# A change to a kernel

A Trainium2 kernel in raw Bass for eight cores. Each change is traced through the code before it is run; then its result is given, and at the end why.

## The inputs

From the reference program:

~~~python
kernel_name = 'mk_prb_d1_jaxref_2048_4c14d1'
~~~

The reference program's inputs, by name, type and shape, before any split over the cores:

~~~text
L0_attn_hidden_states: float32 [8, 2048, 2048]
L0_attn_in_proj_w: float32 [8192, 2048]
L0_attn_conv_w: float32 [4096, 4]
L0_attn_conv_b: float32 [4096]
L0_attn_x_proj_w: float32 [160, 4096]
L0_attn_dt_proj_w: float32 [4096, 128]
L0_attn_dt_proj_b: float32 [4096]
L0_attn_A_log: float32 [4096, 16]
L0_attn_D: float32 [4096]
L0_attn_out_proj_w: float32 [2048, 4096]
L0_ffn_W_g: float32 [8192, 2048]
L0_ffn_W_u: float32 [8192, 2048]
L0_ffn_W_d: float32 [2048, 8192]
~~~

## The kernel

This version passes the check below. Parts that the changes do not touch are left out, as marked.

~~~python
import contextlib
import numpy as np
import concourse.bass as bass
import concourse.mybir as mybir
from concourse.bass_utils import run_bass_kernel_spmd
F32 = mybir.dt.float32
BF16 = mybir.dt.bfloat16
FP8 = mybir.dt.float8e4
AF = mybir.ActivationFunctionType
ALU = mybir.AluOpType
AX = mybir.AxisListType
L = 2048
# ... lines 13 to 15 left out
H = 8192
T = 512
NC = L // T
NT = 16
KD = D // 128
KDI = DI // 128
KH = H // 128
SL = 4 * KDI
G = NC * SL
MAGIC = 12582912.0
# ... lines 26 to 36 stand in the diff
def due(ph, g):
    kind, c, s0, n, items, i0 = ph
    return max(0, min(items, ((g - s0 + 1) * items) // n))
def work(g):
    return [(ph[0], ph[1], ph[5] + i) for ph in PHASES if ph[2] <= g < ph[2] + ph[3]
            for i in range(due(ph, g - 1), due(ph, g))]
# ... lines 43 to 58 stand in the diff
    return [("dt", 0, g // 4 + 2)] if g % 4 == 3 and g // 4 + 2 < NC * KDI else []
def in_end(c):
# ... lines 61 to 67 stand in the diff
    order = list(range(6))
    queue = []
    state = {"piece": 0}
    def release(item):
        kind, c, i = item
# ... lines 73 to 79 stand in the diff
            return "dlt", i + 1
        if kind == "z":
            return "ze", 4 * i + c + 1
        return "xe", c * KDI + i + 1
    def add(item, allowed):
# ... lines 85 to 90 stand in the diff
            if b in used:
                need[used[b][0]] = max(need.get(used[b][0], 0), used[b][1])
            used[b] = release(item)
# ... lines 94 to 101 stand in the diff
    for i in range(2):
        add(("dt", 0, i), range(6))
    for g in range(G):
        now = projecting(g)
        if now and now[0] not in xpw:
# ... lines 107 to 116 stand in the diff
    return QUEUE.index(item) == QUEUE.index(last) + k
_CACHE = {}
def build_program():
    nc = bass.Bass("TRN2", target_bir_lowering=False)
    def dram_in(name, shape):
        return nc.dram_tensor(name, shape, F32, kind="ExternalInput").ap()
    def dram(name, shape, dt):
        return nc.dram_tensor(name, shape, dt, kind="Internal").ap()
    xrow = dram_in("xrow", [NT, 128, D])
    xcol = dram_in("xcol", [KD, 128, L])
    win = dram_in("win", [64, 128, 2048])
    wx = dram_in("wx", [KDI, 128, 160])
    wdt = dram_in("wdt", [KDI, 128, 128])
    wo = dram_in("wo", [16, 2, 128, 2048])
# ... lines 131 to 137 left out
    outT = nc.dram_tensor("outT", [128, KD, L], F32, kind="ExternalOutput").ap()
    xnsp = dram("xnsp", [NC, 128, KD * T], BF16)
    qsp = dram("qsp", [NC, 128, KD * T], BF16)
    xsp = dram("xsp", [NC * KDI, 128, T], BF16)
    zsp = dram("zsp", [NC * KDI, 128, T], BF16)
    bcsp = dram("bcsp", [NC, 32, T], BF16)
    ygsp = dram("ygsp", [NC, 128, KDI * T], BF16)
    guf8 = dram("guf8", [KH, 128, 4096], FP8)
    dnf8 = dram("dnf8", [16, 128, 8192], FP8)
    part = dram("part", [NC, 16, 128, T], F32)
# ... lines 148 to 154 stand in the diff
        s_w = [S[f"w{i}"] for i in range(4)]
        s_wx = [S[f"wx{i}"] for i in range(6)]
        s_wdt = [S[f"wdt{i}"] for i in range(4)]
        s_xst = [S[f"xst{i}"] for i in range(3)]
        s_zst = [S[f"zst{i}"] for i in range(4)]
        s_ygl = [S[f"ygl{i}"] for i in range(4)]
        s_bt = [S[f"bt{i}"] for i in range(4)]
        s_ct = [S[f"ct{i}"] for i in range(4)]
        s_yg = [S[f"yg{i}"] for i in range(2)]
# ... lines 164 to 170 stand in the diff
            return ctx.enter_context(nc.sbuf_tensor(name, shape, dt))
        a_sb = sb("a_sb", [128, KDI, DS], F32)
        convw_sb = sb("convw_sb", [128, KDI, 4], F32)
        convb_sb = sb("convb_sb", [128, KDI], F32)
        dtb_sb = sb("dtb_sb", [128, KDI], F32)
        d_sb = sb("d_sb", [128, KDI], F32)
        hcar = sb("hcar", [128, KDI, DS], F32)
        halo = sb("halo", [128, 2, KDI, 3], F32)
        identb = sb("identb", [128, 128], BF16)
        cst = sb("cst", [128, 2], F32)
        dtlo = sb("dtlo", [128, 2, T], BF16)
        bt = sb("bt", [128, DS, T], BF16)
        ctab = sb("ctab", [128, DS, T], BF16)
        act = sb("act", [128, KD, T], BF16)
        pch = sb("pch", [128, KH, T], BF16)
        ring = sb("ring", [128, 4, 2048], BF16)
        wxr = sb("wxr", [128, 6, 160], BF16)
        wdtr = sb("wdtr", [128, 4, 128], BF16)
# ... lines 189 to 195 stand in the diff
        xcl = sb("xcl", [128, 3, T], BF16)
        zl = sb("zl", [128, 2, T], BF16)
        delta = sb("delta", [128, 2, T], BF16)
        sptmp = sb("sptmp", [128, T], F32)
        dxb = sb("dxb", [128, T], BF16)
        ygt = sb("ygt", [128, 2, T], BF16)
        tmp = sb("tmp", [128, 4, T], F32)
        pb = [ctx.enter_context(nc.psum_tensor(f"pb{i}", [128, 512], F32)) for i in range(8)]
        block = ctx.enter_context(nc.Block())
        ring8 = ring[:].rearrange("p a b -> p (a b)").bitcast(FP8).rearrange("p (a b) -> p a b", a=4)
# ... lines 206 to 209 left out
        zs = tmp[:].rearrange("p a b -> p (a b)").bitcast(BF16).rearrange("p (a b) -> p a b", b=T)
# ... lines 211 to 219 left out
        stat = lnf[:, 0:11 * NT].rearrange("p (a b) -> p a b", b=NT)
# ... lines 221 to 228 left out
        def wait_piece(e, item):
            e.wait_ge(S["piece"], FIRST[item] + PIECES[item[0]])
        def stored(e, lanes, n):
            e.wait_ge(lanes[n % len(lanes)], 16 * (n // len(lanes) + 1))
        @block.sync
        def _(e):
            for dst, src in ((a_sb, alog), (convw_sb, convw), (convb_sb, convb), (dtb_sb, dtb), (d_sb, dvec)):
                e.dma_start(out=dst[:], in_=src).then_inc(S["const"], 16)
            def load_rows(tt):
                if tt >= 8:
                    e.wait_ge(S["tq"], tt - 7)
                    e.wait_ge(S["xn"], tt - 7)
                e.dma_start(out=xr_all[:, tt % 8, :], in_=xrow[tt]).then_inc(S[f"xr{tt % 8}"], 16)
            def load_sign(n):
                if n >= 2:
                    e.wait_ge(S["sgn"], n - 1)
                src = (wgu[n // 4][:, (n % 4) * 1024:(n % 4 + 1) * 1024] if n < 256 else
                       wd[(n - 256) // 8][:, (n % 8) * 1024:(n % 8 + 1) * 1024])
                e.dma_start(out=sgf[:, n % 2, :], in_=src).then_inc(s_sld[n % 2], 16)
            def store_sign(n):
# ... lines 249 to 255 stand in the diff
                    e.dma_start(out=xnsp[c], in_=xnbuf[:].rearrange("p a b -> p (a b)")).then_inc(S["xnst"], 16)
                e.dma_start(out=qsp[c], in_=qbuf[:].rearrange("p a b -> p (a b)")).then_inc(S["qst"], 16)
            def load_xall(c):
                e.wait_ge(S["xnst"], 16 * c)
                e.wait_ge(S["xn"], NT)
                e.wait_ge(S["tq"], NT)
                e.dma_start(out=pf[:, xall[c] * T:(xall[c] + KD) * T], in_=xnsp[c]).then_inc(S[f"xa{c}"], 16)
            def store_x(n):
                e.wait_ge(S["xs"], n + 1)
                e.dma_start(out=xsp[n], in_=xcs[:, n % 3, :]).then_inc(s_xst[n % 3], 16)
# ... lines 266 to 270 left out
            def load_res(n):
                c, out, m = n // 32, (n % 32) // 16, n % 16
                if n >= 2:
                    e.wait_ge(S["evict"], n - 1)
                if m < 2 and not out:
                    e.wait_ge(S["p"], KH * (c + 1))
# ... lines 277 to 280 left out
            def store_stage(n):
                c, out, m = n // 32, (n % 32) // 16, n % 16
                e.wait_ge(S["evict"], n + 1)
                dst = outT[:, m, c * T:(c + 1) * T] if out else part[c, m]
                e.dma_start(out=dst, in_=stg[n % 2]).then_inc(s_stg[n % 2], 16)
            def tables_b(c, q):
                if c == 0:
                    e.wait_ge(S["qst"], 16 * NC)
# ... lines 289 to 293 left out
            def tables_c(c, q):
                if c == 0:
                    e.wait_ge(S["xnst"], 16 * (NC - 1))
# ... lines 297 to 310 left out
            for j in range(KDI):
# ... lines 312 to 326 left out
                if j == KDI - 1:
                    for n in range(EARLY_SIGNS):
                        load_sign(n + 2)
                        store_sign(n)
                if j >= 1:
                    store_x(j - 1)
            store_x(KDI - 1)
# ... lines 334 to 338 left out
            for g in range(G + 4):
                c, i, q = g // SL, g // 4, g % 4
                if q == 3 and 1 <= i <= NC * KDI:
                    j = i - 1
# ... lines 343 to 359 stand in the diff
                    if i >= 2:
# ... lines 361 to 374 stand in the diff
                    for qq in range(4):
                        if g == SL * cc - 4 + qq:
                            tables_b(cc, qq)
                        if g == SL * cc - 2 + qq:
                            tables_c(cc, qq)
            load_res(112)
            load_res(113)
            for m in range(16):
                store_stage(112 + m)
# ... lines 384 to 388 left out
        def _(e):
            tmpI = sptmp[:, 0:128]
            e.iota(tmpI, [[-1, 128]], base=0, channel_multiplier=1,
                   allow_small_or_imprecise_dtypes=True).then_inc(S["iota"], 1)
            def load_wdt(i):
                if i >= 4:
                    e.wait_ge(S["dtp"], i - 3)
                e.dma_start(out=wdtr[:, i % 4, :], in_=wdt[i % KDI]).then_inc(s_wdt[i % 4], 16)
            def load_wx(n):
                if n >= 6:
                    e.wait_ge(S["xp"], n - 5)
                e.dma_start(out=wxr[:, n % 6, :], in_=wx[n % KDI]).then_inc(s_wx[n % 6], 16)
            def load_wx_behind(n):
                for k in ([n - 2] if n % KDI >= 2 else []) + ([n - 1, n] if n % KDI == KDI - 1 else []):
                    load_wx(k)
            def load_w(n, src, f8=False):
                if n >= 4:
                    e.wait_ge(S["piece"], n - 3)
                dst = ring8[:, n % 4, :] if f8 else ring[:, n % 4, :]
                e.dma_start(out=dst, in_=src).then_inc(s_w[n % 4], 16)
            def load_act(kind, c):
                if kind == "xn":
                    wait_piece(e, ("gu", c - 2, KH - 1))
                    e.wait_ge(S["xnst"], 16 * c)
                    src = xnsp[c]
                else:
                    wait_piece(e, ("z", 3, 31) if c == 0 else ("in", c + 1, KDI - 1) if c < 3 else ("gu", 2, KH - 1))
                    e.wait_ge(S["qst"], 16 * (c + 1))
# ... lines 417 to 450 stand in the diff
                load_item(("x0", 0, j))
            for g in range(G):
                if g % 4 == 0 and g // 4 + 4 < NC * KDI:
                    load_wdt(g // 4 + 4)
                for item in work(g):
                    load_item(item)
                    if item[0] == "z":
                        continue
                    if follows(item, ("z", 3, 31), 4):
                        load_act("q", 0)
                    for c in range(2):
                        if follows(item, ("gu", c, KH - 1), 2):
                            load_act("xn", c + 2)
                        if follows(item, ("in", c + 2, KDI - 1), 3):
                            load_act("q", c + 1)
# ... lines 466 to 476 stand in the diff
            state = {"act": 0}
            def wait_banks(item):
                for name, value in FREED[item]:
                    e.wait_ge(S[name], value)
            def wait_w(n):
                e.wait_ge(s_w[n % 4], 16 * (n // 4 + 1))
            def transposes(tt):
                for h in range(4):
                    n = 4 * tt + h
                    if h == 0:
                        e.wait_ge(S["xn"], tt + 1)
                    if h == 2:
                        e.wait_ge(S["rq"], tt + 1)
                    if n >= 2:
                        e.wait_ge(S["te"], n - 1)
                    src = xntok if h < 2 else xqtok
                    bank = pb[6 + n % 2][:].bitcast(BF16)
# ... lines 494 to 496 left out
                    m.then_inc(S["tr"], 1)
            def project_in(item, cols):
                n = FIRST[item]
                wait_banks(item)
                wait_w(n)
                bank = pb[BANKS[item][0]][:]
                for k in range(KD):
                    m = e.matmul(bank, ring[:, n % 4, k * 128:(k + 1) * 128], cols[:, k, :],
                                 start=(k == 0), stop=(k == KD - 1))
                m.then_inc(S["zm" if item[0] == "z" and item[1] < 3 else "piece"], 1)
            def columns(c):
                return pch[:, xall[c]:xall[c] + KD, :]
            def x_proj(n):
                j = n % KDI
                if j == 0 and n > 0:
                    for name, value in XP_FREED[n // KDI]:
                        e.wait_ge(S[name], value)
                e.wait_ge(S["xs"], n + 1)
                e.wait_ge(s_wx[n % 6], 16 * (n // 6 + 1))
                e.matmul(pb[4][:], wxr[:, n % 6, 0:128], xcs[:, n % 3, :], start=(j == 0), stop=(j == KDI - 1))
                e.matmul(pb[5][0:32, :], wxr[:, n % 6, 128:160], xcs[:, n % 3, :],
                         start=(j == 0), stop=(j == KDI - 1)).then_inc(S["xp"], 1)
            def dt_proj(i):
                c = i // KDI
                item = ("dt", 0, i)
                if i % KDI == 0:
                    e.wait_ge(S["xpe"], c + 1)
                wait_banks(item)
                e.wait_ge(s_wdt[i % 4], 16 * (i // 4 + 1))
                e.matmul(pb[BANKS[item][0]][:], wdtr[:, i % 4, :], dtlo[:, c % 2, :],
                         start=True, stop=True).then_inc(S["dtp"], 1)
            def states_sum(g):
                i, q = g // 4, g % 4
                if i == 0:
                    e.wait_ge(S["te"], 4 * NT)
# ... lines 532 to 534 left out
                for s in range(4):
                    m = e.matmul(pb[6 + i % 2][:], identb[:], xb[:, g % 3, s, :],
                                 start=(q + s == 0), stop=(q == 3 and s == 3))
# ... lines 538 to 549 stand in the diff
                        e.wait_ge(S["act"], state["act"])
                    project_in(item, act if c > 1 else columns(1))
                elif kind == "gu":
# ... lines 553 to 557 left out
                    for a in range(2):
                        bank = pb[BANKS[item][a]][:]
                        for k in range(KD):
                            o = (a * KD + k) * 128
                            m = e.matmul(bank, ring8[:, n % 4, o:o + 128], act[:, k, :],
                                         start=(k == 0), stop=(k == KD - 1))
                    m.then_inc(S["piece"], 1)
                elif kind == "dn":
# ... lines 566 to 589 stand in the diff
            e.wait_ge(S["te"], 16)
            for j in range(KDI):
                project_in(("x0", 0, j), act)
# ... lines 593 to 600 left out
            for g in range(G):
# ... lines 602 to 605 left out
                for item in work(g):
                    item_work(item)
                for n in x_items(g - 3):
# ... lines 609 to 616 stand in the diff
            e.memset(cst[:, 1:2], 1e-8)
            e.memset(halo[:].rearrange("p a b c -> p (a b c)"), 0.0).then_inc(S["zero"], 1)
            e.wait_ge(S["iota"], 1)
            e.tensor_single_scalar(identb[:], sptmp[:, 0:128], 0.0, ALU.is_equal).then_inc(S["p0"], 1)
            e.wait_ge(S["aexp"], 1)
            e.tensor_scalar(a_flat, a_flat, -1.0, None, ALU.mult).then_inc(S["negA"], 1)
            cw = convw_sb[:].rearrange("p a b -> p (a b)")
            e.tensor_scalar(cw, cw, 0.5, None, ALU.mult)
            e.tensor_scalar(convb_sb[:], convb_sb[:], 0.5, None, ALU.mult).then_inc(S["half"], 1)
            def tile_stats(tt):
# ... lines 627 to 630 left out
                m.then_inc(S["bn"], 1)
                e.reduce_max(stat[:, 0, tt:tt + 1], xr, AX.X)
                e.wait_ge(S["bn"], tt + 1)
                e.bn_aggr(magg[:, tt, :], bnb[:, tt % 4, :])
                e.tensor_reduce(stat[:, 1, tt:tt + 1], xr, AX.X, ALU.min).then_inc(S["stat"], 1)
            def chain(k):
# ... lines 637 to 639 left out
                e.wait_ge(S["lnr"], 4 * k + 2)
# ... lines 641 to 648 left out
                e.wait_ge(S["lnr"], 4 * k + 4)
# ... lines 650 to 661 left out
            def quantize(tt):
                t = tln[tt % 2]
                e.wait_ge(S["tq"], tt + 1)
                e.tensor_scalar(t, t, MAGIC, MAGIC + 127.0, ALU.add, ALU.min).then_inc(S["q1"], 1)
                e.wait_ge(S["q1"], tt + 1)
                if tt > 0:
                    e.wait_ge(S["tr"], 4 * tt)
                e.tensor_scalar(xqtok, t, MAGIC - 128.0, MAGIC, ALU.max, ALU.subtract).then_inc(S["q2"], 1)
            def conv(n):
                j = n % KDI
                e.wait_ge(S["xe"], n + 1)
                for tap in range(3):
                    if tap > 0:
                        e.wait_ge(S["conv"], 3 * n + tap)
                    e.scalar_tensor_tensor(cacc[:, n % 2, :], xpre[:, n % 2, tap:tap + T],
                                           convw_sb[:, j, tap:tap + 1], cacc[:, n % 2, :],
                                           ALU.mult, ALU.add).then_inc(S["conv"], 1)
            def delta_sum(i):
                e.wait_ge(S["sp"], 3 * i + 3)
                e.tensor_tensor(delta[:, i % 2, :], delta[:, i % 2, :], sptmp[:], ALU.add).then_inc(S["da"], 1)
# ... lines 682 to 716 left out
            def gate(i):
# ... lines 718 to 721 left out
                e.scalar_tensor_tensor(y, xcl[:, i % 3, :], d_sb[:, i % KDI:i % KDI + 1], pb[6 + i % 2][:],
                                       ALU.mult, ALU.add).then_inc(S["y"], 1)
                e.wait_ge(S["y"], i + 1)
                stored(e, s_zl, i)
                e.tensor_tensor(y, y, zl[:, i % 2, :], ALU.mult).then_inc(S["gate"], 1)
            def x_mul(n):
                c = n // KDI
                e.wait_ge(S["xt"], n - KDI * X_TANH[0] + 1)
                e.wait_ge(S["xp"], n - 2)
# ... lines 731 to 733 left out
                e.scalar_tensor_tensor(xcs[:, n % 3, :], xpre[:, n % 2, 0:T], 1.0, cacc[:, n % 2, :],
                                       ALU.add, ALU.mult).then_inc(S["xs"], 1)
            def p_mul(u):
                c = u // KH
                item = ("gu", c, u % KH)
                t = tmp[:, u % 3, :]
                e.wait_ge(S["silu"], u + 1)
                if c in GU_TANH:
                    e.scalar_tensor_tensor(t, t, 1.0, pb[BANKS[item][0]][:], ALU.add, ALU.mult).then_inc(S["pt"], 1)
                    e.wait_ge(S["pt"], u + 1)
                if u == 0:
                    wait_piece(e, ("z", 3, 31))
                if u == 48:
                    wait_piece(e, ("in", 1, KDI - 1))
# ... lines 748 to 754 stand in the diff
                    stored(e, s_stg, n - 2)
                if c in GU_TANH and not out:
                    e.scalar_tensor_tensor(stg[n % 2], pb[BANKS[item][0]][:], 0.5, res[n % 2],
                                           ALU.mult, ALU.add).then_inc(S["evict"], 1)
                else:
                    e.tensor_tensor(stg[n % 2], pb[BANKS[item][0]][:], res[n % 2], ALU.add).then_inc(S["evict"], 1)
            for tt in range(4):
                tile_stats(tt)
            chain(0)
# ... lines 764 to 766 left out
            chain(1)
# ... lines 768 to 780 left out
            e.wait_ge(S["te"], 4 * NT)
            dbx(0)
            for g in range(G + 3):
                q = g % 4
                if g < G:
                    scan(g)
                if 1 <= g <= G:
                    h_c(g - 1)
                if q == 2 and g >= 6:
                    gate((g - 6) // 4)
                if q == 1 and g // 4 + 1 < NC * KDI:
                    delta_sum(g // 4 + 1)
                if q == 3 and g // 4 + 1 < NC * KDI:
                    dx(g // 4 + 1)
# ... lines 795 to 810 stand in the diff
                add_residual(112 + m)
        @block.scalar
# ... lines 813 to 821 stand in the diff
                e.wait_ge(S["stat"], 4 * k + 4)
                e.activation(st(6, k), var, AF.Ln, bias=eps5).then_inc(ln, 1)
                e.wait_ge(ln, 4 * k + 1)
                e.activation(st(2, k), st(6, k), AF.Exp, scale=-0.5).then_inc(ln, 1)
                e.wait_ge(S["chain"], 13 * k + 2)
# ... lines 827 to 829 left out
            def scale_rows(tt):
                e.wait_ge(S["chain"], 13 * (tt // 4) + 13)
                if tt >= 2:
                    e.wait_ge(S["q2"], tt - 1)
                e.activation(tln[tt % 2], xr_all[:, tt % 8, :], AF.Identity, scale=stt(4, tt),
                             bias=stt(8, tt)).then_inc(S["tq"], 1)
            def norm_rows(tt):
                if tt > 0:
                    e.wait_ge(S["tr"], 4 * (tt - 1) + 2)
                e.activation(xntok, xr_all[:, tt % 8, :], AF.Identity, scale=stt(2, tt),
                             bias=stt(7, tt)).then_inc(S["xn"], 1)
            def rescale(tt):
                e.wait_ge(S["q2"], tt + 1)
                e.activation(xqtok, xqtok, AF.Copy, scale=stt(5, tt)).then_inc(S["rq"], 1)
            def evict_transposed(tt):
                c, o = tt // 4, (tt % 4) * 128
                for h in range(4):
                    n = 4 * tt + h
                    e.wait_ge(S["tr"], n + 1)
                    if tt % 4 == 0 and h == 0 and c > 1:
                        e.wait_ge(S["xnst"], 16 * (c - 1))
                    if tt % 4 == 0 and h == 2 and c > 0:
                        e.wait_ge(S["qst"], 16 * c)
                    dst = qbuf if h >= 2 else (act if c == 0 else xnbuf)
                    e.activation(dst[:, (h % 2) * 8:(h % 2 + 1) * 8, o:o + 128],
                                 pb[6 + n % 2][:].bitcast(BF16).rearrange("p (a b) -> p a b", b=128),
                                 AF.Copy).then_inc(S["te"], 1)
            def evict_x(n, bank):
                c, j = n // KDI, n % KDI
                if n >= 2:
                    e.wait_ge(S["conv"], 3 * (n - 1))
                    e.wait_ge(S["xs"], n - 1)
                e.wait_ge(S["halo"], n - KDI + 1) if c > 0 else e.wait_ge(S["zero"], 1)
                e.activation(xpre[:, n % 2, 0:3], halo[:, c % 2, j, :], AF.Copy)
                e.activation(xpre[:, n % 2, 3:3 + T], bank, AF.Copy)
                e.activation(halo[:, (c + 1) % 2, j, :], bank[:, T - 3:T], AF.Copy).then_inc(S["halo"], 1)
                e.activation(cacc[:, n % 2, :], bank, AF.Identity, scale=convw_sb[:, j, 3:4],
                             bias=convb_sb[:, j:j + 1]).then_inc(S["xe"], 1)
            def silu_x(n):
                c = n // KDI
                e.wait_ge(S["conv"], 3 * n + 3)
                if c in X_TANH:
                    e.activation(xpre[:, n % 2, 0:T], cacc[:, n % 2, :], AF.Tanh).then_inc(S["xt"], 1)
                else:
                    if n >= 3:
                        e.wait_ge(S["xp"], n - 2)
                        stored(e, s_xst, n - 3)
                    if c > 0 and n % KDI < 3:
                        e.wait_ge(S["bcst"], 16 * c)
                    e.activation(xcs[:, n % 3, :], cacc[:, n % 2, :], AF.Silu, scale=2.0).then_inc(S["xs"], 1)
            def silu_z(j, c):
# ... lines 881 to 884 left out
                if j >= 2:
                    e.wait_ge(s_zst[c], 16 * (j - 1))
                e.activation(zs[:, (j % 2) * 4 + c, :], pb[BANKS[("z", c, j)][0]][:], AF.Silu).then_inc(S["ze"], 1)
            def evict_proj(c):
                if c > 0:
                    e.wait_ge(S["bcst"], 16 * c)
                e.wait_ge(S["xp"], KDI * (c + 1))
# ... lines 892 to 895 left out
                e.activation(bcs(c), pb[5][0:32, :], AF.Copy).then_inc(S["xpe"], 1)
# ... lines 897 to 924 left out
            def convert(g):
                j, q = (g // 4) % KDI, g % 4
                e.wait_ge(S["scan"], g + 1)
                e.activation(xb[:, g % 3, :, :], dA[:, g % 2, :, :], AF.Copy).then_inc(S["cvt"], 1)
                e.activation(hcar[:, j, 4 * q:4 * q + 4], dA[:, g % 2, :, T - 1], AF.Copy).then_inc(S["hcar"], 1)
            def silu_g(u):
# ... lines 931 to 933 left out
                if u % KH < 3:
                    if c == 0:
                        for cc in range(NC):
                            e.wait_ge(s_zst[cc], 16 * KDI)
                    else:
                        e.wait_ge(S["evict"], 32 * c)
# ... lines 940 to 943 left out
                if c in GU_TANH:
                    e.activation(tmp[:, u % 3, :], pb[BANKS[item][0]][:], AF.Tanh, scale=0.5).then_inc(S["silu"], 1)
                else:
                    e.activation(tmp[:, u % 3, :], pb[BANKS[item][0]][:], AF.Silu).then_inc(S["silu"], 1)
            e.wait_ge(S["const"], 80)
            e.activation(a_flat, a_flat, AF.Exp).then_inc(S["aexp"], 1)
# ... lines 950 to 978 left out
            for n in range(EARLY_SIGNS):
                sign(n)
# ... lines 981 to 984 left out
            e.wait_ge(S["negA"], 1)
            for s in range(4):
                exps(0, s)
# ... lines 988 to 993 stand in the diff
                    xi = ("in", n // KDI, n % KDI)
                    wait_piece(e, xi)
                    evict_x(n, pb[BANKS[xi][0]][:])
                for s in range(4):
                    if s == 2:
                        for n in x_items(g - 2):
                            if n // KDI in X_TANH:
# ... lines 1001 to 1008 stand in the diff
                for n in signs[2:]:
                    sign(n)
                for u in gu_units(g - 1):
                    if u // KH in GU_TANH:
                        silu_g(u)
                for n in x_items(g - 2):
                    if n // KDI not in X_TANH:
                        silu_x(n)
                for j in z_items(g - 1):
                    for cc in range(NC):
                        silu_z(j, cc)
                for u in gu_units(g - 1):
                    if u // KH not in GU_TANH:
# ... lines 1022 to 1026 left out
def kernel(L0_attn_hidden_states, L0_attn_in_proj_w, L0_attn_conv_w,
# ... lines 1028 to 1031 left out
    B = x.shape[0]
# ... lines 1033 to 1041 left out
    win = tiles(L0_attn_in_proj_w, 64, 16).reshape(64, 128, 2048)
    wx = np.ascontiguousarray(f(L0_attn_x_proj_w).T.reshape(KDI, 128, 160))
    wdt = np.ascontiguousarray(f(L0_attn_dt_proj_w).reshape(KDI, 128, 128).transpose(0, 2, 1))
    wo = np.ascontiguousarray(
# ... lines 1046 to 1069 left out
~~~

## The check

Each version is built for the chip and then run in the instruction-level simulator with its race detector on. The run must end, and the outputs must be finite and agree with the reference within bounds. A version can fail by a data race, a semaphore race, a deadlock, NaN or inf, wrong values, a read of memory that it has not written, or a refusal by the build. The simulator fills memory that was never written with NaN and refuses most reads of bytes that still belong to an earlier tile.

## Change 1, to the kernel above

~~~diff
--- before.py
+++ after.py
@@ -26,11 +26,11 @@
 N_PIECE = 384
 EARLY_SIGNS = 4
 PHASES = (
-    ("z", 0, 0, 62, 32, 0),
-    ("in", 1, 62, 36, 32, 0), ("gu", 0, 66, 32, 24, 0), ("gu", 0, 98, 34, 40, 24),
-    ("dn", 0, 132, 34, 16, 0), ("in", 2, 136, 38, 32, 0), ("out", 0, 170, 16, 16, 0), ("gu", 1, 187, 62, 64, 0),
-    ("dn", 1, 249, 36, 16, 0), ("in", 3, 254, 46, 32, 0), ("out", 1, 287, 19, 16, 0), ("gu", 2, 307, 62, 64, 0),
-    ("dn", 2, 369, 29, 16, 0), ("out", 2, 399, 16, 16, 0), ("gu", 3, 416, 62, 64, 0), ("dn", 3, 478, 30, 16, 0),
+    ("z", 0, 0, 60, 64, 0),
+    ("in", 1, 60, 40, 32, 0), ("gu", 0, 63, 37, 22, 0), ("gu", 0, 100, 40, 42, 22),
+    ("dn", 0, 141, 37, 32, 0), ("in", 2, 143, 39, 32, 0), ("out", 0, 179, 16, 32, 0), ("gu", 1, 197, 61, 64, 0),
+    ("dn", 1, 258, 35, 32, 0), ("in", 3, 262, 46, 32, 0), ("out", 1, 294, 19, 32, 0), ("gu", 2, 314, 60, 64, 0),
+    ("dn", 2, 374, 29, 32, 0), ("out", 2, 403, 15, 32, 0), ("gu", 3, 420, 60, 64, 0), ("dn", 3, 480, 31, 32, 0),
 )
 GU_TANH = (0,)
 X_TANH = (1, 2)
@@ -43,16 +43,16 @@
 def x_items(g):
     return [c * KDI + i for kind, c, i in work(g) if kind == "in"]
 def z_items(g):
-    return [i for kind, c, i in work(g) if kind == "z"]
+    return [i // 2 for kind, c, i in work(g) if kind == "z" and i % 2 == 1]
 def gu_units(g):
     return [c * KH + i for kind, c, i in work(g) if kind == "gu"]
 def evictions(g):
-    return [32 * c + (16 if kind == "out" else 0) + i for kind, c, i in work(g)
-            if kind in ("dn", "out")]
+    return [32 * c + (16 if kind == "out" else 0) + i // 2 for kind, c, i in work(g)
+            if kind in ("dn", "out") and i % 2 == 1]
 def signs_due(g):
     if g < 0:
         return EARLY_SIGNS
-    return min(N_PIECE, EARLY_SIGNS + 2 * (g + 1) + max(0, g + 1 - 98))
+    return min(N_PIECE, EARLY_SIGNS + 2 * (g + 1) + max(0, g + 1 - 100))
 def sign_pieces(g):
     return range(signs_due(g - 1), signs_due(g))
 def dt_items(g):
@@ -61,7 +61,9 @@
     return [ph[2] + ph[3] for ph in PHASES if ph[0] == "in" and ph[1] == c][0]
 def projecting(g):
     return [ph[1] for ph in PHASES if ph[0] == "in" and ph[2] <= g <= ph[2] + ph[3] + 5]
-PIECES = {"x0": 1, "z": 1, "in": 1, "gu": 1, "dn": 2, "out": 2, "dt": 0}
+def z_chunks(i):
+    return (0, 1) if i % 2 == 0 else (2, 3)
+PIECES = {"x0": 1, "z": 1, "in": 1, "gu": 1, "dn": 1, "out": 1, "dt": 0}
 def tables():
     first, banks, waits, xpw = {}, {}, {}, {}
     used = {}
@@ -73,7 +75,7 @@
         if kind == "gu":
             return "p", c * KH + i + 1
         if kind in ("dn", "out"):
-            return "evict", 32 * c + (16 if kind == "out" else 0) + i + 1
+            return "evict", 32 * c + (16 if kind == "out" else 0) + i // 2 + 1
         if kind == "x0":
             return "xe", i + 1
         if kind == "dt":
@@ -85,6 +87,11 @@
         kind, c, i = item
         first[item] = state["piece"]
         state["piece"] += (c == 3) if kind == "z" else PIECES[kind]
+        if kind not in ("dt", "x0") and (kind != "z" or c == 3):
+            queue.append(item)
+        if kind in ("dn", "out") and i % 2 == 1:
+            banks[item], waits[item] = banks[(kind, c, i - 1)], []
+            return
         mine = [b for b in order if b in allowed][:2 if kind == "gu" else 1]
         need = {}
         for b in mine:
@@ -94,8 +101,6 @@
             order.remove(b)
             order.append(b)
         banks[item], waits[item] = mine, sorted(need.items())
-        if kind not in ("dt", "x0") and (kind != "z" or c == 3):
-            queue.append(item)
     for j in range(KDI):
         add(("x0", 0, j), range(4))
     used[4] = used[5] = ("xpe", 1)
@@ -107,10 +112,13 @@
             xpw[now[0]] = sorted({used[4], used[5]})
             used[4] = used[5] = ("xpe", now[0] + 1)
         for item in dt_items(g) + work(g):
-            for c in range(4) if item[0] == "z" else (item[1],):
-                add((item[0], c, item[2]), range(4) if now else range(6))
-    for m in range(16):
-        add(("out", 3, m), range(6))
+            if item[0] == "z":
+                for c in z_chunks(item[2]):
+                    add(("z", c, item[2] // 2), range(4) if now else range(6))
+            else:
+                add(item, range(4) if now else range(6))
+    for i in range(32):
+        add(("out", 3, i), range(6))
     return first, banks, waits, xpw, queue
 FIRST, BANKS, FREED, XP_FREED, QUEUE = tables()
 def follows(item, last, k):
@@ -148,7 +156,7 @@
     names = ("const p0 aexp iota negA xr0 xr1 xr2 xr3 xr4 xr5 xr6 xr7 bn stat lnr chain tq q1 q2 rq xn tr te xnst qst wx0 wx1 wx2 wx3 wx4 wx5 "
              "wdt0 wdt1 wdt2 wdt3 w0 w1 w2 w3 piece xe ze xpre conv xs xst0 xst1 xst2 zst0 zst1 zst2 zst3 zm xa1 xa2 xa3 half xt "
              "xp xpe bcst bt0 bt1 bt2 bt3 ct0 ct1 ct2 ct3 dtp dlt sp da dx dbx exp scan cvt hcar hc ns "
-             "y gate yg0 yg1 xl0 xl1 xl2 zl0 zl1 sld0 sld1 sgn sst0 sst1 act ygl0 ygl1 ygl2 ygl3 silu p evict "
+             "y gate yg0 yg1 xl0 xl1 xl2 zl0 zl1 sld0 sld1 sgn sst0 sst1 sst2 act ygl0 ygl1 ygl2 ygl3 silu p evict "
              "pt res0 res1 stg0 stg1 prod halo zero").split()
     with contextlib.ExitStack() as ctx:
         S = {n: ctx.enter_context(nc.semaphore("s_" + n)) for n in names}
@@ -164,7 +172,7 @@
         s_xl = [S[f"xl{i}"] for i in range(3)]
         s_zl = [S[f"zl{i}"] for i in range(2)]
         s_sld = [S[f"sld{i}"] for i in range(2)]
-        s_sst = [S[f"sst{i}"] for i in range(2)]
+        s_sst = [S[f"sst{i}"] for i in range(3)]
         s_res = [S[f"res{i}"] for i in range(2)]
         s_stg = [S[f"stg{i}"] for i in range(2)]
         def sb(name, shape, dt):
@@ -189,7 +197,7 @@
         dA = sb("dA", [128, 2, 4, T], F32)
         xb = sb("xb", [128, 3, 4, T], BF16)
         sgf = sb("sgf", [128, 2, 1024], F32)
-        sg8 = sb("sg8", [128, 2, 1024], FP8)
+        sg8 = sb("sg8", [128, 3, 1024], FP8)
         xpre = sb("xpre", [128, 2, 516], F32)
         cacc = sb("cacc", [128, 2, T], F32)
         xcs = sb("xcs", [128, 3, T], BF16)
@@ -249,7 +257,7 @@
                 e.wait_ge(S["sgn"], n + 1)
                 dst = (guf8[n // 4][:, (n % 4) * 1024:(n % 4 + 1) * 1024] if n < 256 else
                        dnf8[(n - 256) // 8][:, (n % 8) * 1024:(n % 8 + 1) * 1024])
-                e.dma_start(out=dst, in_=sg8[:, n % 2, :]).then_inc(s_sst[n % 2], 16)
+                e.dma_start(out=dst, in_=sg8[:, n % 3, :]).then_inc(s_sst[n % 3], 16)
             def store_ln(c):
                 e.wait_ge(S["te"], 4 * (4 * c + 4))
                 if c > 0:
@@ -343,17 +351,6 @@
                     e.wait_ge(S["gate"], j + 1)
                     e.dma_start(out=ygsp[j // KDI][:, (j % KDI) * T:(j % KDI + 1) * T],
                                 in_=ygt[:, j % 2, :]).then_inc(s_yg[j % 2], 16)
-                if g < G:
-                    for n in sign_pieces(g):
-                        if n + 2 < N_PIECE:
-                            load_sign(n + 2)
-                        store_sign(n)
-                for n in x_items(g - 2):
-                    store_x(n)
-                for j in z_items(g - 1):
-                    for cc in range(NC):
-                        e.wait_ge(S["ze"], 4 * j + cc + 1)
-                        e.dma_start(out=zsp[cc * KDI + j], in_=zs[:, (j % 2) * 4 + cc, :]).then_inc(s_zst[cc], 16)
                 if q == 3 and i + 2 < NC * KDI:
                     load_xc(i + 2)
                 if q == 2 and i < NC * KDI:
@@ -361,14 +358,25 @@
                         e.wait_ge(S["gate"], i - 1)
                     e.wait_ge(s_zst[i // KDI], 16 * (i % KDI + 1))
                     e.dma_start(out=zl[:, i % 2, :], in_=zsp[i]).then_inc(s_zl[i % 2], 16)
-                for n in evictions(g - 2):
-                    store_stage(n)
                 for n in evictions(g - 1):
                     if n % 32 < 2:
                         load_res(n)
                 for n in evictions(g):
                     if n % 32 >= 2:
                         load_res(n)
+                if g < G:
+                    for n in sign_pieces(g):
+                        if n + 2 < N_PIECE:
+                            load_sign(n + 2)
+                        store_sign(n)
+                for n in x_items(g - 3):
+                    store_x(n)
+                for j in z_items(g - 1):
+                    for cc in range(NC):
+                        e.wait_ge(S["ze"], 4 * j + cc + 1)
+                        e.dma_start(out=zsp[cc * KDI + j], in_=zs[:, (j % 2) * 4 + cc, :]).then_inc(s_zst[cc], 16)
+                for n in evictions(g - 2):
+                    store_stage(n)
                 for cc in range(1, NC):
                     if g == in_end(cc) + 6:
                         store_bc(cc)
@@ -417,34 +425,34 @@
                     src = qsp[c]
                 e.dma_start(out=actf, in_=src).then_inc(S["act"], 16)
             def load_yg(c):
-                wait_piece(e, ("dn", c, 15))
+                wait_piece(e, ("dn", c, 31))
                 for s in range(2):
                     e.wait_ge(s_yg[s], 16 * 16 * (c + 1))
                 for h in range(4):
                     e.dma_start(out=pf[:, h * 4096:(h + 1) * 4096],
                                 in_=ygsp[c][:, h * 4096:(h + 1) * 4096]).then_inc(s_ygl[h], 16)
+            def signs_stored(n):
+                for k in range(n - 2, n + 1):
+                    stored(e, s_sst, k)
             def load_item(item):
                 kind, c, i = item
-                n = FIRST[item]
+                n = FIRST[item] if kind != "z" else 0
                 if kind in ("x0", "in"):
                     load_w(n, win[i])
                     load_wx_behind(c * KDI + i)
-                elif kind == "z":
-                    load_w(n, win[KDI + i])
+                elif kind == "z" and i % 2 == 0:
+                    n = FIRST[("z", 0, i // 2)]
+                    load_w(n, win[KDI + i // 2])
                 elif kind == "gu":
                     if c == 0:
-                        e.wait_ge(s_sst[0], 16 * (2 * i + 2))
-                        e.wait_ge(s_sst[1], 16 * (2 * i + 2))
+                        signs_stored(4 * i + 3)
                     load_w(n, guf8[i], True)
                 elif kind == "dn":
                     if c == 0:
-                        e.wait_ge(s_sst[0], 16 * (128 + 4 * i + 4))
-                        e.wait_ge(s_sst[1], 16 * (128 + 4 * i + 4))
-                    load_w(n, dnf8[i][:, 0:4096], True)
-                    load_w(n + 1, dnf8[i][:, 4096:8192], True)
-                else:
-                    load_w(n, wo[i, 0])
-                    load_w(n + 1, wo[i, 1])
+                        signs_stored(256 + 4 * i + 3)
+                    load_w(n, dnf8[i // 2][:, (i % 2) * 4096:(i % 2 + 1) * 4096], True)
+                elif kind == "out":
+                    load_w(n, wo[i // 2, i % 2])
             for i in range(4):
                 load_wdt(i)
             for j in range(KDI):
@@ -466,11 +474,11 @@
                     if follows(item, ("gu", 2, KH - 1), 2):
                         load_act("q", 3)
                     for c in range(3):
-                        if follows(item, ("dn", c, 15), 2):
+                        if follows(item, ("dn", c, 31), 3):
                             load_yg(c)
-            for m in range(16):
-                load_item(("out", 3, m))
-                if m == 1:
+            for i in range(32):
+                load_item(("out", 3, i))
+                if i == 3:
                     load_yg(3)
         @block.tensor
         def _(e):
@@ -538,12 +546,12 @@
                 m.then_inc(S["ns"], 1)
             def item_work(item):
                 kind, c, i = item
-                n = FIRST[item]
+                n = FIRST[item] if kind != "z" else 0
                 if kind == "z":
-                    for cc in range(NC):
-                        if i == 0 and cc > 0:
+                    for cc in z_chunks(i):
+                        if i < 2 and cc > 0:
                             e.wait_ge(S[f"xa{cc}"], 16)
-                        project_in(("z", cc, i), columns(cc) if cc > 0 else act)
+                        project_in(("z", cc, i // 2), columns(cc) if cc > 0 else act)
                 elif kind == "in":
                     if i == 0 and c > 1:
                         state["act"] += 16
@@ -566,24 +574,22 @@
                     if i == 0:
                         e.wait_ge(S["p"], KH * (c + 1))
                     wait_banks(item)
-                    bank = pb[BANKS[item][0]][:]
-                    for h in range(2):
-                        wait_w(n + h)
-                        for k in range(32):
-                            m = e.matmul(bank, ring8[:, (n + h) % 4, k * 128:(k + 1) * 128], pch[:, 32 * h + k, :],
-                                         start=(h + k == 0), stop=(h == 1 and k == 31))
-                        m.then_inc(S["piece"], 1)
+                    wait_w(n)
+                    bank, h = pb[BANKS[item][0]][:], i % 2
+                    for k in range(32):
+                        m = e.matmul(bank, ring8[:, n % 4, k * 128:(k + 1) * 128], pch[:, 32 * h + k, :],
+                                     start=(h + k == 0), stop=(h == 1 and k == 31))
+                    m.then_inc(S["piece"], 1)
                 else:
                     wait_banks(item)
-                    bank = pb[BANKS[item][0]][:]
-                    for h in range(2):
-                        wait_w(n + h)
-                        for k in range(16):
-                            if i == 0 and k % 8 == 0:
-                                e.wait_ge(s_ygl[2 * h + k // 8], 16 * (c + 1))
-                            m = e.matmul(bank, ring[:, (n + h) % 4, k * 128:(k + 1) * 128], pch[:, 16 * h + k, :],
-                                         start=(h + k == 0), stop=(h == 1 and k == 15))
-                        m.then_inc(S["piece"], 1)
+                    wait_w(n)
+                    bank, h = pb[BANKS[item][0]][:], i % 2
+                    for k in range(16):
+                        if i < 2 and k % 8 == 0:
+                            e.wait_ge(s_ygl[2 * h + k // 8], 16 * (c + 1))
+                        m = e.matmul(bank, ring[:, n % 4, k * 128:(k + 1) * 128], pch[:, 16 * h + k, :],
+                                     start=(h + k == 0), stop=(h == 1 and k == 15))
+                    m.then_inc(S["piece"], 1)
             e.wait_ge(S["p0"], 1)
             for tt in range(4):
                 transposes(tt)
@@ -609,8 +615,8 @@
                     x_proj(n)
             states_sum(G - 2)
             states_sum(G - 1)
-            for m in range(16):
-                item_work(("out", 3, m))
+            for i in range(32):
+                item_work(("out", 3, i))
         @block.vector
         def _(e):
             e.memset(cst[:, 0:1], 1e-5)
@@ -748,7 +754,7 @@
                 e.tensor_tensor(pch[:, u % KH, :], t, pb[BANKS[item][1]][:], ALU.mult).then_inc(S["p"], 1)
             def add_residual(n):
                 c, out, m = n // 32, (n % 32) // 16, n % 16
-                item = ("out" if out else "dn", c, m)
+                item = ("out" if out else "dn", c, 2 * m + 1)
                 wait_piece(e, item)
                 e.wait_ge(s_res[n % 2], 16 * (n // 2 + 1))
                 if n >= 2:
@@ -795,16 +801,12 @@
                 for n in x_items(g - 2):
                     if n // KDI in X_TANH:
                         x_mul(n)
-                for u in gu_units(g - 1):
-                    if u // KH in GU_TANH:
-                        p_mul(u)
                 if g + 1 < G:
                     dbx(g + 1)
                 for n in x_items(g - 1):
                     conv(n)
                 for u in gu_units(g - 1):
-                    if u // KH not in GU_TANH:
-                        p_mul(u)
+                    p_mul(u)
                 for n in evictions(g - 1):
                     add_residual(n)
             for m in range(16):
@@ -813,9 +815,9 @@
         def _(e):
             def sign(n):
                 e.wait_ge(s_sld[n % 2], 16 * (n // 2 + 1))
-                if n >= 2:
-                    stored(e, s_sst, n - 2)
-                e.activation(sg8[:, n % 2, :], sgf[:, n % 2, :], AF.Sign, saturate=False).then_inc(S["sgn"], 1)
+                if n >= 3:
+                    stored(e, s_sst, n - 3)
+                e.activation(sg8[:, n % 3, :], sgf[:, n % 2, :], AF.Sign, saturate=False).then_inc(S["sgn"], 1)
             def chain(k):
                 mean, var = magg[:, 4 * k:4 * k + 4, 0], magg[:, 4 * k:4 * k + 4, 1]
                 ln = S["lnr"]
@@ -988,6 +990,8 @@
             for g in range(G):
                 c, i, q = g // SL, g // 4, g % 4
                 signs = list(sign_pieces(g))
+                for n in signs[:1]:
+                    sign(n)
                 if g >= 1 and (g - 1) // SL < NC - 1:
                     convert(g - 1)
                 for n in x_items(g - 1):
@@ -1001,8 +1005,8 @@
                                 silu_x(n)
                     if g + 1 < G:
                         exps(g + 1, s)
-                    if s % 2 == 1:
-                        for n in signs[s // 2:s // 2 + 1]:
+                    if s == 1:
+                        for n in signs[1:2]:
                             sign(n)
                 if q == 0 and i + 1 < NC * KDI:
                     softplus(i + 1)
~~~

### Trace

1. The diff, hunk by hunk.
 - PHASES: new starts and lengths; z becomes 64 half-items, dn and out 32 half-items each.
 - `z_items`, `evictions`: report an output only at its odd half. `signs_due`: knee 98 becomes 100.
 - `z_chunks`, `PIECES`: dn and out count 1 piece per half.
 - `tables`: the odd half of dn/out reuses its even half's bank; z adds two chunks per half; the queue append moves up.
 - Semaphore sst2, `s_sst` with 3 lanes, `sg8` with 3 slots, `store_sign` modulo 3.
 - Sync loop: the sign, x, z and stage stores move below the xc/zl loads and `load_res`; `store_x` goes from g-2 to g-3.
 - GpSimd: `load_yg` thresholds, `signs_stored`, per-half `load_item`, final loop of 32.
 - Tensor: `item_work` per half, final loop of 32.
 - Vector: `add_residual` waits for item 2m+1; one `p_mul` loop after `conv`.
 - Scalar: `sign` on 3 slots, sign calls re-placed.

2. Sign ring. `sign(n)` waits `stored(e, s_sst, n - 3)` and writes `sg8[:, n % 3, :]`; `store_sign(n)` reads the same slot and adds 16 to lane n%3. For n=3, lane 0 must reach 16, the store of n=0. Store 3 follows sgn 4, which follows that wait, so two stores never share a lane in flight. `sgf` keeps 2 slots, and `load_sign(n+2)` waits sgn n+1. The slots and lanes agree. With up to 3 signs per step, `signs[:1]`, `signs[1:2]` and `signs[2:]` cover them all.

3. Do fp8 weights arrive in time? `signs_stored(4*i+3)` checks pieces 4i+1 to 4i+3 on all three lanes; earlier ones are implied by the lane counts. gu 0 item 63 at g=139 needs 256 signs, and `signs_due(139)` = 4+280+40 = 324. dn item i reads `dnf8[i // 2]` from column (i%2)*4096, which is pieces 256+4i to 256+4i+3. At g=142 dn item 0 needs 260, with more than 324 due. All 384 are due by g=159, where about 16 dn items have been reached. The supply leads the demand.

4. z pieces and banks. For j=0, `("z",0,0)` to `("z",3,0)` get one `FIRST`, since only c=3 advances the count. `load_item` loads on the even half, `project_in` waits the same ring slot for both halves, and the c=3 matmul alone increments piece. Banks are released at ze 4j+c+1. At g=14 two halves (14, 15) run; item 15 takes the banks of item 12 (j=6), evicted by Scalar at iteration 14 from `z_items(13)`. No printed line makes that eviction need Tensor's iteration 14 items.

5. dn/out halves share a bank: the odd half has `banks[(kind, c, i - 1)]` and an empty wait list, with `start=(h + k == 0)` and `stop=(h == 1 and k == ...)`. Between the halves other items take other banks from the LRU order; the bank's recorded release is evict 32c+...+i//2+1, the right output. The accumulation stays one group in its own bank, so the Trainium skill's rule on the first matmul clearing the written bits of a whole bank does no harm here.

6. The sync loop. The old body of iteration g stored signs, x and z, and only then loaded zl. The new body runs in this order: yg store, `load_xc`, zl load, `load_res`, signs, `store_x`, z stores, `store_stage`. The zl load reads:
 `if q == 2 and i < NC * KDI:` ... `e.wait_ge(s_zst[i // KDI], 16 * (i % KDI + 1))`.
 The z store is `for j in z_items(g - 1)`, and its DMA carries `.then_inc(s_zst[cc], 16)`. Is the store for j=i always issued in an earlier iteration than the zl load of i?

7. First trips by hand. The z phase is ("z", 0, 0, 60, 64, 0), so due(g) = ((g+1)*64)//60.
 - due(0) = 64//60 = 1: work(0) is half 0, even, so `z_items(0)` is [].
 - due(1) = 128//60 = 2: work(1) is half 1, odd, so `z_items(1)` is [0].
 - due(2) = 192//60 = 3: half 2, even.
 Sync at g=0 looks at `z_items(-1)`, which is empty; at g=1 it looks at `z_items(0)`, which is empty. The store of j=0 therefore belongs to iteration g=2.
 At g=2, i = 2//4 = 0 and q = 2, so the zl branch is entered. The gate wait is skipped because i<2, and the queue then waits `s_zst[0]` >= 16*(0+1) = 16.
 The only DMA that could raise `s_zst[0]` to 16 comes later in that same iteration, on that same engine's program.

8. Can anything else raise `s_zst[0]`? The printed increments of those lanes are only on this z store. Left-out parts before the loop cannot hold a j=0 z store, because zs is filled by `silu_z`, driven by `z_items(g - 1)` from the Tensor work of the g loop, and the removed lines held the very block that was moved. The sync program is blocked at a wait whose increment lies below it. In the old text z had 32 items over 62 steps: due(1) = 64//62 = 1, item 0 at g=1, stored at g=2 above the zl load, so the same iteration sufficed. The new order removes that.

9. Spread of the stall. Sync never issues zl load 0, which Vector's `gate(0)` at g=6 would need at `stored(e, s_zl, 0)`. Signs for g=2 are not loaded further or stored, so Scalar's `sign` stops too, and with it exps and evictions. The stop holds on every schedule, since it is program order within one engine.

10. Other moved waits, briefly. `load_res(n)` now precedes `store_stage` and waits for the eviction of n-2, which needs the store of n-4. The densest step is out 2 at g=417 (halves 29 to 31, outputs 14 and 15): output 15 waits evict of 13 in Vector iteration 417, which needs output 11 stored, step 414+2 = 416, an earlier sync iteration. `store_x` at g-3: `x_mul(n)` at t+2 needs n-3 stored, issued by iteration t at the latest. `load_yg(2)` follows out half 2, whose own load waits only for pieces before dn 31; the three tests raise nothing.

11. Weighing. The ring, bank and sign changes hold on the printed lines. The z store below the zl load is met at g=2, within the first steps, and no timing avoids it. The forecast is a hang: sync waits for `s_zst[0]` at 16 while the DMA that would increment it stands later in its own stream.

Verdict before the run: it deadlocks (chance of passing: 3 in 100).

### Result

The version was refused by the build.

~~~text
AssertionError: ran out of SBUF while allocating tensor tmp (dt.float32[128, 4, 512]); need 8192B, have 7200B (base=222144, top=229344)
  line 1056, in kernel: _CACHE["nc"] = build_program()
  line 210, in build_program: tmp = sb("tmp", [128, 4, T], F32)
  line 179, in sb: return ctx.enter_context(nc.sbuf_tensor(name, shape, dt))
~~~

## Trying a fix

The message says that `tmp`, float32 [128, 4, 512], needs 8192 bytes and finds 229344 - 222144 = 7200, a shortage of 992. The change's only enlarged allocation is `sg8`, from two to three slots of 1024 FP8 elements: 1024 bytes more per partition. Before it, `tmp` had 8224 bytes and fitted with 32 to spare. A repair has to supply 992 bytes. Taking them from `wxr`, `wdtr` or another ring would alter a second set of slots and waits, so the third sign slot goes, with its lane, indices and wait distance. The refusal comes before any run, so it hides the fault of steps 6 to 8: the zl load waits for `s_zst[0]` at 16 in iteration 2, above the z store that supplies it. The z stores therefore go back above that load. The half items and the other moves stay.

~~~diff
--- before.py
+++ after.py
@@ -157,5 +157,5 @@
              "wdt0 wdt1 wdt2 wdt3 w0 w1 w2 w3 piece xe ze xpre conv xs xst0 xst1 xst2 zst0 zst1 zst2 zst3 zm xa1 xa2 xa3 half xt "
              "xp xpe bcst bt0 bt1 bt2 bt3 ct0 ct1 ct2 ct3 dtp dlt sp da dx dbx exp scan cvt hcar hc ns "
-             "y gate yg0 yg1 xl0 xl1 xl2 zl0 zl1 sld0 sld1 sgn sst0 sst1 sst2 act ygl0 ygl1 ygl2 ygl3 silu p evict "
+             "y gate yg0 yg1 xl0 xl1 xl2 zl0 zl1 sld0 sld1 sgn sst0 sst1 act ygl0 ygl1 ygl2 ygl3 silu p evict "
              "pt res0 res1 stg0 stg1 prod halo zero").split()
     with contextlib.ExitStack() as ctx:
@@ -173,5 +173,5 @@
         s_zl = [S[f"zl{i}"] for i in range(2)]
         s_sld = [S[f"sld{i}"] for i in range(2)]
-        s_sst = [S[f"sst{i}"] for i in range(3)]
+        s_sst = [S[f"sst{i}"] for i in range(2)]
         s_res = [S[f"res{i}"] for i in range(2)]
         s_stg = [S[f"stg{i}"] for i in range(2)]
@@ -198,5 +198,5 @@
         xb = sb("xb", [128, 3, 4, T], BF16)
         sgf = sb("sgf", [128, 2, 1024], F32)
-        sg8 = sb("sg8", [128, 3, 1024], FP8)
+        sg8 = sb("sg8", [128, 2, 1024], FP8)
         xpre = sb("xpre", [128, 2, 516], F32)
         cacc = sb("cacc", [128, 2, T], F32)
@@ -258,5 +258,5 @@
                 dst = (guf8[n // 4][:, (n % 4) * 1024:(n % 4 + 1) * 1024] if n < 256 else
                        dnf8[(n - 256) // 8][:, (n % 8) * 1024:(n % 8 + 1) * 1024])
-                e.dma_start(out=dst, in_=sg8[:, n % 3, :]).then_inc(s_sst[n % 3], 16)
+                e.dma_start(out=dst, in_=sg8[:, n % 2, :]).then_inc(s_sst[n % 2], 16)
             def store_ln(c):
                 e.wait_ge(S["te"], 4 * (4 * c + 4))
@@ -352,4 +352,8 @@
                     e.dma_start(out=ygsp[j // KDI][:, (j % KDI) * T:(j % KDI + 1) * T],
                                 in_=ygt[:, j % 2, :]).then_inc(s_yg[j % 2], 16)
+                for j in z_items(g - 1):
+                    for cc in range(NC):
+                        e.wait_ge(S["ze"], 4 * j + cc + 1)
+                        e.dma_start(out=zsp[cc * KDI + j], in_=zs[:, (j % 2) * 4 + cc, :]).then_inc(s_zst[cc], 16)
                 if q == 3 and i + 2 < NC * KDI:
                     load_xc(i + 2)
@@ -372,8 +376,4 @@
                 for n in x_items(g - 3):
                     store_x(n)
-                for j in z_items(g - 1):
-                    for cc in range(NC):
-                        e.wait_ge(S["ze"], 4 * j + cc + 1)
-                        e.dma_start(out=zsp[cc * KDI + j], in_=zs[:, (j % 2) * 4 + cc, :]).then_inc(s_zst[cc], 16)
                 for n in evictions(g - 2):
                     store_stage(n)
@@ -433,5 +433,5 @@
                                 in_=ygsp[c][:, h * 4096:(h + 1) * 4096]).then_inc(s_ygl[h], 16)
             def signs_stored(n):
-                for k in range(n - 2, n + 1):
+                for k in range(n - 1, n + 1):
                     stored(e, s_sst, k)
             def load_item(item):
@@ -816,7 +816,7 @@
             def sign(n):
                 e.wait_ge(s_sld[n % 2], 16 * (n // 2 + 1))
-                if n >= 3:
-                    stored(e, s_sst, n - 3)
-                e.activation(sg8[:, n % 3, :], sgf[:, n % 2, :], AF.Sign, saturate=False).then_inc(S["sgn"], 1)
+                if n >= 2:
+                    stored(e, s_sst, n - 2)
+                e.activation(sg8[:, n % 2, :], sgf[:, n % 2, :], AF.Sign, saturate=False).then_inc(S["sgn"], 1)
             def chain(k):
                 mean, var = magg[:, 4 * k:4 * k + 4, 0], magg[:, 4 * k:4 * k + 4, 1]
~~~

Two sign slots give `tmp` 8224 bytes again, so the allocation fits. The z stores for j=0 now precede the zl load in iteration 2. They wait for Scalar's iteration 2, whose two signs need only loads and stores that sync issued in iteration 1. With three signs per iteration, the third waits for a store of the same iteration, and the waits above that store concern earlier steps or the first sign of the same iteration. The remaining risk lies in the half items' banks, loads and left-out lines. Chance of passing: 77 in 100.

The patched version deadlocked.

~~~text
DeadlockException: Deadlock detected!
simulate(): machine quiescent with 5 timeline(s) still parked — deadlock:
  Core 0: ACT waits for PE, PE waits for DVE, DVE waits for ACT.
  Core 0: ACT is stuck at I-46394 (EventSemaphore, just after kernel.py:931): s_piece (Sem140) is 197 and must be >= 198. PE I-14490 (Matmult, kernel.py:512) would add 1, but comes 17 instructions after I-14473, where PE is stuck; 474 more instructions would add to it.
  Core 0: PE is stuck at I-14473 (EventSemaphore, just before kernel.py:512): s_evict (Sem203) is 9 and must be >= 10. DVE I-34206 (TensorScalarPtr, kernel.py:763) would add 1, but comes 16 instructions after I-34190, where DVE is stuck; 118 more instructions would add to it.
[cut]
~~~

### A second try, on top of the first

The SBUF refusal and the zl stall are gone, and a bank fault that they hid shows. Counting pieces from `PHASES`, `("in", 2, 17)` has `FIRST` 197 and runs at g=164, just after `("dn", 0, 19)`. The even half 18 took its bank at g=162; in 15, dt 42 and in 16 then took the other three of `range(4)`. The odd half returns before `order` is touched, so in 17 gets the bank of output 9, just finished, and waits for evict 10. Vector reaches that in iteration 165 behind `x_mul` and `conv`, which need Scalar's iteration 165; Scalar waits there for piece 198, which is in 17. The message's end is cut, but these waits close the ring. The odd half must count as a use of its bank. Fixing `order` covers dn and out alike, where moving `add_residual` would change Vector's program.

~~~diff
--- before.py
+++ after.py
@@ -92,4 +92,7 @@
         if kind in ("dn", "out") and i % 2 == 1:
             banks[item], waits[item] = banks[(kind, c, i - 1)], []
+            for b in banks[item]:
+                order.remove(b)
+                order.append(b)
             return
         mine = [b for b in order if b in allowed][:2 if kind == "gu" else 1]
~~~

In 17 now takes the bank of in 15, released by Scalar's iteration 163. With four banks, one iteration touches at most dt, in, an odd half and a new even half, so no allocation meets a bank of its own iteration. Between two halves at most three other items take banks, so an open sum keeps its bank. The new order changes every later release wait; the remaining doubt is a wait in a left-out line or a late load. Chance of passing: 79 in 100.

The patched version passed the check.

The pass confirms that the two sign slots fit and that moving an odd half's bank back in `order` removes the ring. It was not run on a chip. The patch cures both faults and the zl stall, giving up the third sign slot and the z stores' later place. "every later release wait" is too strong, since LRU order alters only some. "at most dt, in, an odd half and a new even half" omits a gu item's two banks. No run tested the z-store hunk alone.

## Why change 1 failed

The rule for the refusal is a fixed capacity: all `sb` tensors of a partition share one limit. It comes from the allocator's top in the message. The Trainium skill's SBUF page agrees roughly: 224 KiB active, about 208 KiB after the 16 KiB DMA scratch. Only the small margin of the two-slot layout protected these lines.

The rule for the deadlock is that a Tensor item may wait for an eviction only if Scalar and Vector can reach that eviction without this item or anything behind it on Tensor. An allocator that hands out the least recently used bank keeps to that here once a bank's age counts from the last write of its group. Before the change one dn or out item did both halves and was allocated as it ran, so the two ages could not differ.

On a chip. The build refuses this version, so no program exists and nothing reaches a chip.

The trace in hindsight. Step 2 priced only the lanes and slots of `sg8[:, n % 3, :]`; "The slots and lanes agree" never asked whether a third slot fits, and step 11 then called the ring changes sound. The printed shapes allow the sum. With KD and DS 16, KDI 32 and KH 64, read off the loops and weight shapes, the tensors before `tmp` total 205608 B unpadded. Adding 8192 B gives 213800 B, against about 212,800 B; the two-slot version gives 212776 B.

Steps 6 to 9 describe a separate fault that stands in the printed order. No run shows it, since the build stops first; the patched version puts the stores back above the load. Ranking it first was the error, because allocation fails before any wait executes.

Step 5 checked that the accumulation stays one group and that the release names the right output. It did not ask which item gets the bank next, and how soon. Step 11's claim that the bank changes hold was therefore wrong: two halves in different iterations make the bank look older than it is.

To carry over. When a change adds a slot to an SBUF ring, add up every `sb` shape in bytes per partition before tracing semaphores: here the kernel had 32 B to spare and one 1024 B slot broke the build. When it splits an item over iterations, age its bank from the last part, and check that the next taker waits only for work that can finish without that taker or anything after it on its engine.
